# A change to a kernel

A Trainium2 kernel in raw Bass. Each change is traced through the code before it is run; then its result is given, and at the end why.

## The inputs

The reference program's inputs, by name, type and shape:

~~~text
x: float32 [2, 2048, 512]
ctx_1024: float32 [2, 128, 512]
mask_Bx1x1xS2_ik0: int32 [2, 1, 1, 128]
mask_1x1xSxS2_ik0: int32 [1, 1, 2048, 128]
g_xattn: float32 [1]
g_ffn: float32 [1]
L0_xattn_Wq: float32 [512, 512]
L0_xattn_bq: float32 [512]
L0_xattn_Wk: float32 [512, 512]
L0_xattn_bk: float32 [512]
L0_xattn_Wv: float32 [512, 512]
L0_xattn_bv: float32 [512]
L0_ffn_router: float32 [512, 8]
L0_ffn_experts_gate: float32 [8, 512, 256]
L0_ffn_experts_up: float32 [8, 512, 256]
L0_ffn_experts_down: float32 [8, 256, 512]
L0_ffn_shared_gate: float32 [512, 512]
L0_ffn_shared_up: float32 [512, 512]
L0_ffn_shared_down: float32 [512, 512]
~~~

## The kernel

This version passes the check below. Parts that the changes do not touch are left out, as marked.

~~~python
from contextlib import ExitStack
import concourse.bass as bass
import numpy as np
from concourse import mybir
F32, F16 = mybir.dt.float32, mybir.dt.float16
I32, U32 = mybir.dt.int32, mybir.dt.uint32
# ... lines 7 to 13 stand in the diff
H, D = 16, 32
NX, DX, DS, TOP = 8, 256, 512, 2
TOK = B * S
NT = TOK // P
EC = E // P
HG = H // EC
REGION = TOK
# ... lines 21 to 28 left out
TINY = 2.0 ** -100
EXPONENT = 0x7F800000
def build(nc, x, ctx_t, pad, sub, gates, wq_t, wk_t, wv_t, bq, bk, bv, router, w_gu, w_down, s_gu, s_down, out):
# ... lines 32 to 40 left out
    with ExitStack() as ctx:
        def sb(name, shape, dt=F32):
            return ctx.enter_context(nc.sbuf_tensor(name, shape, dt))
        def sems(names):
            return [ctx.enter_context(nc.semaphore(n)) for n in names.split()]
        bank = [ctx.enter_context(nc.psum_tensor(f"bank{i}", [P, 512], F32)) for i in range(8)]
        CH = 2048
        EXPERT_CHUNKS, SHARED_CHUNKS = NX * EC * 2 * DX // CH, EC * 2 * DS // CH
        CHUNKS = EXPERT_CHUNKS + SHARED_CHUNKS
        XD = DX // P * E
        DOWN_CHUNKS = NX * XD // CH
        ALL_CHUNKS = CHUNKS + DOWN_CHUNKS
        weights = sb("weights", [P, ALL_CHUNKS * CH])
        gu = weights[:, :].bitcast(F16)
        DOWN_AT = CHUNKS * 2 * CH
        def raw(i):
            return weights[:, bass.ds((i + 1) * CH, CH)]
        def halves(i):
            return [gu[:, bass.ds((2 * i + k) * CH, CH)] for k in range(2)]
# ... lines 60 to 65 left out
        ident = sb("ident", [P, P])
        ident16 = sb("ident16", [P, P], F16)
        before = sb("before", [P, P], F16)
        ones = sb("ones", [P, P], F16)
        pad_raw = sb("pad_raw", [P, B, T], I32)
        pad_bias = sb("pad_bias", [P, B, T])
        pad_keep = sb("pad_keep", [P, B, T])
        gate_raw = sb("gate_raw", [P, 2])
        gate = sb("gate", [P, 2])
        bq_s = sb("bq_s", [P, EC])
        bk_s = sb("bk_s", [P, EC])
# ... lines 77 to 84 stand in the diff
        region_at = sb("region_at", [P, NX])
        token_no = sb("token_no", [P, HALF, B], I32)
        step_at = sb("step_at", [P, NT])
        upto_e = sb("upto_e", [P, NX, NX])
        slot_no = sb("slot_no", [P, SLOTS])
        zeros_i = sb("zeros_i", [P, LISTS // P], I32)
        seen = sb("seen", [P, NX], F16)
        prob_all = sb("prob_all", [P, NT * TOP])
        row_list = sb("row_list", [P, NT * TOP])
        row_all = sb("row_all", [P, NT * TOP], U32)
        slot_row = sb("slot_row", [P, SLOTS], I32)
        slot_expert = sb("slot_expert", [P, SLOTS], I32)
        ARENA = 21 * 1024
        arena = sb("arena", [P, ARENA])
# ... lines 99 to 112 left out
        last_raw = arena[:, top[0] - 4 * E:top[0]]
# ... lines 114 to 182 left out
        f_h_lo = [carve(DS // 2).bitcast(F16) for _ in range(2)]
        f_top = carve(1)
        f_size = [carve(1) for _ in range(4)]
        f_scale = [carve(1) for _ in range(2)]
        f_back = [carve(1) for _ in range(4)]
        f_ht = carve(DS).bitcast(F16)
        f_c0, f_c1, f_c2 = carve(E), carve(E), carve(E)
# ... lines 190 to 196 stand in the diff
        id_here, xg_here = (sems(f"{n}0 {n}1 {n}2 {n}3") for n in ("id_here", "xg_here"))
# ... lines 198 to 205 stand in the diff
        s_done, max_done, shift_done, exp_done, pt_done, pt_ready, av_done, neg_done = sems(
            "s_done max_done shift_done exp_done pt_done pt_ready av_done neg_done")
        inv_done, attn_done = sems("inv_done0 inv_done1"), sems("attn_done0 attn_done1")
        x1_ready, ln2_stats, ln2_mv, ln2_eps, ln2_std, xn2_ready = sems(
            "x1_ready ln2_stats ln2_mv ln2_eps ln2_std xn2_ready")
        x2t_done, x2t_hi_ready, x2t_ready, logits_done, logit_max, logit_shift, r_exp_done, r_inv_done, r_top_done = sems(
            "x2t_done x2t_hi_ready x2t_ready logits_done logit_max logit_shift r_exp_done r_inv_done r_top_done")
        r_idx_done, first_done, chosen_done, rank_done, at_row_done, row_f_done, row_ready, tok_ready, seen_done, seen_zero = sems(
            "r_idx_done first_done chosen_done rank_done at_row_done row_f_done row_ready tok_ready seen_done seen_zero")
        pass1_over, counts_done, scale_step, plan_step, plan_ready = sems(
            "pass1_over counts_done scale_step plan_step plan_ready")
        gt_done, g_hi_ready, g_lo_ready, gu_done, g_act_ready, g_h_ready, g_top_done, g_size_done, g_scale_done, g_h_hi_done, g_h_lo_done, g_ht_done, g_ht_ready, gd_done, g_y_ready = sems(
            "gt_done g_hi_ready g_lo_ready gu_done g_act_ready g_h_ready g_top_done g_size_done g_scale_done g_h_hi_done g_h_lo_done g_ht_done g_ht_ready gd_done g_y_ready")
        f_idx_ready, fu_done, f_act_ready, f_h_ready, f_top_done, f_size_done, f_scale_done, f_h_hi_done, f_h_lo_done, f_ht_done, f_ht_ready, fd_done, f_c0_done, f_c1_done, f_c2_done, f_out_ready = sems(
# ... lines 220 to 232 left out
        def pipeline(eng, body, total, lag, span=2, beside=None, inside=None, head=0, start=0):
            head = max(head, lag + 2 + span - 1) // span
            def written_out(its):
                for it in its:
                    body(it // span, it % span)
                    if beside is not None:
                        beside(it)
            written_out(range(start, head * span))
            with eng.Fori(head, total // span) as J:
                for v in range(span):
                    body(J, v)
                    if inside is not None:
                        inside(J, v)
            written_out(range(total // span * span, total + lag))
# ... lines 247 to 249 left out
        LAG1, LAG2, LAG3, SPAN2 = 8, 4, 4, 4
        SPLIT_STEP = 1
        HEAD1 = 12
        peak_order = [i for pair in zip(range(CHUNKS), range(CHUNKS, ALL_CHUNKS)) for i in pair] + list(range(DOWN_CHUNKS, CHUNKS))
        PEAK_AT, peak_counts = 2, [2, 2, 2, 2, 2, 1, 1, 1, 1]
        def found_at(it):
# ... lines 256 to 261 stand in the diff
        def down_raw(i):
            return raw(i) if i < ALL_CHUNKS - 1 else last_raw
        w_gu_flat = w_gu.rearrange("p x c n -> p (x c n)")
        s_gu_flat = s_gu.rearrange("p c n -> p (c n)")
        w_down_flat = w_down.rearrange("p x c n -> p (x c n)")
        def chunk_src(i):
            if i >= CHUNKS:
                return w_down_flat[:, (i - CHUNKS) * CH:(i - CHUNKS + 1) * CH]
            n = EXPERT_CHUNKS
            return w_gu_flat[:, i * CH:(i + 1) * CH] if i < n else s_gu_flat[:, (i - n) * CH:(i - n + 1) * CH]
        assert NT // 2 - SPLIT_J == CHUNKS
        block = ctx.enter_context(nc.Block())
        @block.sync
        def _(sp):
            sp.dma_start(ctx_s, ctx_t).then_inc(kv_in, 16)
            sp.dma_start(wk_s, wk_t).then_inc(kv_in, 16)
            for dst, src in ((gate_raw[:, :], gates), (bq_s[:, :], bq), (bk_s[:, :], bk), (bv_s, bv),
                             (router_s[:, :, :], router), (pad_raw[:, :, :], pad)):
                sp.dma_start(dst, src).then_inc(small_in, 16)
            sp.dma_start(wq_raw, wq_t.rearrange("p c n -> p (c n)")).then_inc(wq_in, 16)
            sp.dma_start(wv_s, wv_t).then_inc(v_in, 16)
            def body(J, v):
                n, j, u = tile(J, v, 6)
                if live(n, NT):
                    sp.wait_ge(x1_ready, n + 1)
                    sp.dma_start(x1_dram[bass.ds(j * P + u * S, P), :], x1[u]).then_inc(x1_out[u], 16)
                n, j, u = tile(J, v, 7)
                if live(n, NT):
                    sp.wait_ge(xn2_ready, n + 1)
                    sp.dma_start(xn_dram[bass.ds(j * P + u * S, P), :], xn2[u]).then_inc(xn2_out[u], 16)
                    sp.wait_ge(x2t_ready, n + 1)
                    sp.dma_start(xt_dram[bass.ds(n, 1)].rearrange("a p d -> (a p) d"), x2t[u]).then_inc(x2t_out[u], 16)
                n, j, u = tile(J, v, 0)
                if live(n, NT):
                    need(sp, xn_ready, n - 1)
                    sp.dma_start(x_in[u], x_tiles[bass.ds(j + u * HALF, 1)].rearrange("a p d -> (a p) d")).then_inc(x_here[u], 16)
                    if u == 0:
                        need(sp, sub_set, j)
                        sp.dma_start(sub_raw, sub_tiles[bass.ds(j, 1)].rearrange("a p d -> (a p) d")).then_inc(sub_here, 16)
                n, j, u = tile(J, v, 4)
                if live(n, NT):
                    need(sp, x1_ready, n - 1)
                    sp.dma_start(x_res[u], x_tiles[bass.ds(j + u * HALF, 1)].rearrange("a p d -> (a p) d")).then_inc(res_here[u], 16)
# ... lines 305 to 311 stand in the diff
                sp.wait_ge(xn2_out[u], 16 * HALF)
                sp.wait_ge(x2t_out[u], 16 * HALF)
                sp.wait_ge(rows_out[u], 16 * TOP * HALF)
            sp.wait_ge(plan_ready, 1)
            sp.drain().then_inc(pass1_over, 1)
            sp.wait_ge(pass1_over, 5)
            def body2(J, v):
                s, j, u = tile(J, v, 0, 4, SPAN2)
                if live(s, SLOTS):
                    need(sp, xg_here[u], 16 * j)
                    r = sp.value_load(slot_row[0:1, bass.ds(s, 1)], min_val=0, max_val=LISTS - P)
                    sp.dma_start(id_in[u], list_dram[bass.ds(r, P), :]).then_inc(id_here[u], 16)
            def body3(J, v):
                n, j, u = tile(J, v, 0)
                if live(n, NT):
                    need(sp, fu_done, n - 1)
                    sp.dma_start(f_x[u], xt_dram[bass.ds(n, 1)].rearrange("a p d -> (a p) d")).then_inc(f_x_here[u], 16)
                n, j, u = tile(J, v, 2)
                if live(n, NT):
                    need(sp, f_out_ready, n - 1)
                    sp.dma_start(f_x1[u], x1_dram[bass.ds(j * P + u * S, P), :]).then_inc(f_x1_here[u], 16)
            def beside2(it):
                if it == 3:
                    sp.wait_ge(prep_lo, 1 + ALL_CHUNKS)
                    sp.dma_start(swd_raw, s_down.rearrange("p c n -> p (c n)")).then_inc(swd_in, 16)
                if it >= SLOTS:
                    body3((it - SLOTS) // 2, (it - SLOTS) % 2)
            pipeline(sp, body2, SLOTS, LAG2, SPAN2, beside=beside2)
            pipeline(sp, body3, NT, LAG3, start=LAG2)
        @block.gpsimd
        def _(pool):
            g = nc.gpsimd
            g.memset(ident[:, :], 0.0).then_inc(pool_set, 1)
            g.memset(ones[:, :], 1.0).then_inc(pool_set, 1)
# ... lines 346 to 352 stand in the diff
            g.affine_select(out=before[:, :], in_=ones[:, :], compare_op=ALU.is_gt, fill=0.0, base=0,
                            pattern=[[1, P]], channel_multiplier=-1).then_inc(const_set, 1)
            g.iota(expert_no[:, :], [[1, NX]], base=0, channel_multiplier=0, allow_small_or_imprecise_dtypes=True).then_inc(const_set, 1)
            g.iota(region_at[:, :], [[REGION, NX]], base=0, channel_multiplier=0, allow_small_or_imprecise_dtypes=True).then_inc(const_set, 1)
            g.iota(token_no[:, :, :], [[P, HALF], [S, B]], base=0, channel_multiplier=1).then_inc(const_set, 1)
            g.iota(step_at[:, :], [[P, NT]], base=0, channel_multiplier=0, allow_small_or_imprecise_dtypes=True).then_inc(const_set, 1)
            g.iota(slot_no[:, :], [[1, SLOTS]], base=0, channel_multiplier=0, allow_small_or_imprecise_dtypes=True).then_inc(const_set, 1)
            g.iota(upto_e[:, :, :], [[1, NX], [-1, NX]], base=0, channel_multiplier=0, allow_small_or_imprecise_dtypes=True).then_inc(const_set, 1)
            pool.wait_ge(small_in, 96)
            pool.wait_ge(const_set, 8)
            g.tensor_scalar(upto_e[:, :, :], upto_e[:, :, :], 0.0, None, ALU.is_ge).then_inc(const_set, 1)
# ... lines 364 to 371 stand in the diff
                def shift(k):
                    n, j, u = tile(J, v, 3)
                    if live(n, NT):
                        pool.wait_ge(max_done, group(n, k))
                        sc = score[u].rearrange("p (h t) -> p h t", h=H)[:, k * HG:(k + 1) * HG, :]
                        mx = peaks_of[u][:, k * HG:(k + 1) * HG].unsqueeze(2).to_broadcast([P, HG, T])
# ... lines 378 to 380 left out
                if live(n, NT):
                    if u == 0:
                        hold(pool, pool_passed, (sub_here, 16 * (j + 1)))
                        g.tensor_scalar(sub_bias, sub_raw, 0.0, MASKED, ALU.is_equal, ALU.mult).then_inc(sub_set, 1)
                    pool.wait_ge(sub_set, j + 1)
                    need(pool, max_done, group(n - 2, EC - 1))
                    g.tensor_tensor(mask_bias[u], sub_bias, pad_keep[:, u, :], ALU.mult).then_inc(mask_half, 1)
# ... lines 388 to 399 left out
                if live(n, NT):
# ... lines 401 to 405 left out
                    g.tensor_scalar(norm[u][:, 2:3], mv[u][:, 0:1], norm[u][:, 1:2], -1.0, ALU.mult, ALU.mult).then_inc(ln1_norm, 1)
                n, j, u = tile(J, v, 8)
                if live(n, NT):
                    need(pool, rows_out[u], 16 * TOP * j)
                    g.tensor_copy(tok_i[u], token_no[:, :, :].rearrange("p j b -> p (j b)")[:, bass.ds(n, 1)]).then_inc(tok_ready, 1)
                    hold(pool, pool_passed, (tok_ready, n + 1), (row_ready, n + 1))
# ... lines 412 to 422 stand in the diff
                s, j, u = tile(J, v, 0, 4, SPAN2)
                if live(s, SLOTS):
                    hold(pool, pool_passed, (gt_done, s - 3), (id_here[u], 16 * (j + 1)))
                    g.indirect_dma_start(xg[u], None, xn_dram, bass.IndirectOffsetOnAxis(ap=id_in[u], axis=0)).then_inc(xg_here[u], 16)
            def body3(J, v):
                n, j, u = tile(J, v, 1)
                if live(n, NT):
                    need(pool, f_y_here[u], 16 * TOP * j)
                    for k in range(TOP):
                        g.tensor_copy(f_idx[u][k], row_all[:, bass.ds(n * TOP + k, 1)]).then_inc(f_idx_ready, 1)
                    hold(pool, pool_passed, (f_idx_ready, n * TOP + TOP), (f_c2_done, n - 1))
# ... lines 434 to 442 stand in the diff
                if it >= SLOTS:
                    body3((it - SLOTS) // 2, (it - SLOTS) % 2)
            pipeline(pool, body2, SLOTS, LAG2, SPAN2, beside=beside2)
            pipeline(pool, body3, NT, LAG3, start=LAG2)
        @block.scalar
        def _(act):
            a = nc.scalar
            act.wait_ge(small_in, 96)
# ... lines 451 to 459 stand in the diff
                if live(n, NT):
                    act.wait_ge(xt_done, n + 1)
                    need(act, q_done, n)
                    a.activation(x_hi, bank[0][:, :], ACT.Copy, scale=X_SCALE).then_inc(hi_ready, 1)
                def take_probs(k):
                    n, j, u = tile(J, v, 4)
# ... lines 466 to 479 left out
                if live(n, NT):
                    act.wait_ge(logit_shift, n + 1)
                    need(act, r_idx_done, n)
                    a.activation(r_exp, bank[1][:, 0:NX], ACT.Exp, scale=w_back[:, 4:5], bias=logit_neg, accum_out=r_sum).then_inc(r_exp_done, 1)
# ... lines 484 to 506 left out
                if live(n, NT):
                    act.wait_ge(q_done, n + 1)
                    need(act, s_done, group(n - 2, EC - 1))
                    for c in range(EC):
                        last = a.activation(q_t[u][:, c * P:(c + 1) * P], bank[0][:, c * P:(c + 1) * P], ACT.Identity,
                                            scale=w_back[:, 0:1], bias=bq_s[:, c:c + 1])
                    last.then_inc(q_ready, 1)
            def beside(it):
                for i in found_at(it + 2):
                    if i >= CHUNKS:
                        act.dma_start(weights[:, i * CH:(i + 1) * CH], chunk_src(i)).then_inc(chunk_in[i], 16)
                        continue
                    if i == CHUNKS - 1:
                        act.wait_ge(peak_step, 2 * DOWN_CHUNKS)
# ... lines 521 to 534 stand in the diff
                    return
                i = J - SPLIT_J
                act.wait_ge(prep_lo, i + 1)
                a.activation(halves(i)[0], raw(i), ACT.Copy, scale=w_scale[:, 1:2]).then_inc(prep_hi, 1)
            pipeline(act, body, NT, LAG1, beside=beside, inside=inside, head=HEAD1)
            down_high(ALL_CHUNKS - 1)
            a.drain().then_inc(pass1_over, 1)
            act.wait_ge(pass1_over, 5)
            def body2(J, v):
# ... lines 544 to 549 left out
                if live(s, SLOTS):
                    act.wait_ge(g_y_ready, s + 1)
                    act.dma_start(y_dram[bass.ds(s * P, P), :], g_y[u]).then_inc(y_out[u], 16)
# ... lines 553 to 563 left out
                if live(s, SLOTS):
                    act.wait_ge(gu_done, s + 1)
                    need(act, g_h_ready, s - 1)
                    a.activation(g_act[u], bank[2 + u][:, 0:DX], ACT.Silu, scale=w_back[:, 1:2]).then_inc(g_act_ready, 1)
            def body3(J, v):
# ... lines 569 to 574 left out
                if live(n, NT):
                    act.wait_ge(f_out_ready, n + 1)
                    act.dma_start(out_tiles[bass.ds(j + u * HALF, 1)].rearrange("a p d -> (a p) d"), f_out[u]).then_inc(f_out_done[u], 16)
                n, j, u = tile(J, v, 2)
                if live(n, NT):
                    act.wait_ge(f_scale_done, n + 1)
                    need(act, f_ht_done, n - 1)
                    a.activation(f_h_hi[u], f_h[u], ACT.Copy, scale=f_scale[u]).then_inc(f_h_hi_done, 1)
                n, j, u = tile(J, v, 1)
                if live(n, NT):
                    act.wait_ge(fu_done, n + 1)
                    need(act, f_h_ready, n - 1)
# ... lines 587 to 593 stand in the diff
            pipeline(act, body2, SLOTS, LAG2, SPAN2, beside=beside2)
            pipeline(act, body3, NT, LAG3, start=LAG2)
            for u in range(2):
                act.wait_ge(f_out_done[u], 16 * HALF)
        @block.vector
# ... lines 599 to 626 stand in the diff
            d.scalar_tensor_tensor(wq[:, 1, :], wq_raw, w_scale[:, 0:1], wq[:, 0, :], ALU.mult, ALU.subtract).then_inc(prep_lo, 1)
            def keys_and_values():
                dve.wait_ge(small_in, 96)
                dve.wait_ge(kv_set, 1)
                for c in range(EC):
                    dve.wait_ge(kv_mm, 1)
                    for h in range(HG):
                        rows = slice(h * D, (h + 1) * D)
                        d.tensor_scalar(kbd[rows, :, c, h * T:(h + 1) * T], bank[c][rows, 0:B * T].rearrange("p (b t) -> p b t", b=B),
                                        bk_s[rows, c:c + 1], float(D) ** -0.5, ALU.add, ALU.mult)
                dve.wait_ge(kv_mm, 2)
# ... lines 638 to 640 left out
                last.then_inc(kv_set, 1)
            dve.wait_ge(gate_set, 2)
            dve.wait_ge(const_set, 11)
            dve.wait_ge(seen_zero, 1)
            def body(J, v):
# ... lines 646 to 655 left out
                def normalise(half, lag):
                    n, j, u = tile(J, v, lag)
                    if live(n, NT):
# ... lines 659 to 663 left out
                        d.tensor_tensor(attn[:, half * hs * D:(half + 1) * hs * D].rearrange("p (h d) -> p h d", h=hs), av[:, :, 0:D],
                                        inv.unsqueeze(2).to_broadcast([P, hs, D]), ALU.mult).then_inc(attn_done[half], 1)
# ... lines 666 to 670 left out
                if live(n, NT):
# ... lines 672 to 674 left out
                    d.tensor_scalar(xn2[u], x1[u], mv2[u][:, 0:1], norm2[u][:, 1:2], ALU.subtract, ALU.mult).then_inc(xn2_ready, 1)
                n, j, u = tile(J, v, 2)
                if live(n, NT):
                    dve.wait_ge(hi_ready, n + 1)
                    d.scalar_tensor_tensor(x_lo, bank[0][:, :], X_SCALE, x_hi, ALU.mult, ALU.subtract).then_inc(lo_ready, 1)
# ... lines 680 to 686 left out
                if live(n7, NT):
                    dve.wait_ge(logits_done, n7 + 1)
                    d.tensor_reduce(logit_top, bank[1][:, 0:NX], AX.X, ALU.max, negate=True).then_inc(logit_max, 1)
                    dve.wait_ge(logit_max, n7 + 1)
                    d.tensor_scalar(logit_neg, logit_top, w_back[:, 4:5], None, ALU.mult).then_inc(logit_shift, 1)
                maxima(1)
                normalise(1, 5)
                if live(n5, NT):
# ... lines 695 to 698 left out
                    d.scalar_tensor_tensor(x1[u5], attn, gate[:, 0:1], x_res[u5], ALU.mult, ALU.add).then_inc(x1_ready, 1)
# ... lines 700 to 709 left out
                if live(n, NT):
                    dve.wait_ge(max_done, group(n, EC - 1))
                    need(dve, exp_done, group(n - 1, EC - 1))
                    d.tensor_scalar(peaks_neg, peaks_of[u][:, H - HG:H], -1.0, None, ALU.mult).then_inc(neg_done, 1)
# ... lines 714 to 719 left out
                if live(n8, NT):
                    dve.wait_ge(at_row_done, n8 + 1)
                    d.tensor_tensor_reduce(junk[0], at_row, first[u8], 1.0, 0.0, ALU.mult, ALU.add, row_f[:, 0:1])
                    d.tensor_tensor_reduce(junk[1], at_row, second[u8], 1.0, 0.0, ALU.mult, ALU.add, row_f[:, 1:2]).then_inc(row_f_done, 1)
                if live(n7, NT):
# ... lines 725 to 728 left out
                    d.tensor_scalar(prob_all[:, bass.ds(n7 * TOP, TOP)], r_top[:, 0:TOP], r_inv, None, ALU.mult)
# ... lines 730 to 732 left out
                if live(n, NT):
                    dve.wait_ge(x2t_hi_ready, n + 1)
                    d.scalar_tensor_tensor(x2t[u][:, E:2 * E], bank[1][:, :], X_SCALE, x2t[u][:, 0:E], ALU.mult, ALU.subtract).then_inc(x2t_ready, 1)
# ... lines 736 to 738 left out
                if live(n8, NT):
# ... lines 740 to 742 left out
                    d.tensor_copy(row_list[:, bass.ds(n8 * TOP, TOP)], row_f)
# ... lines 744 to 747 left out
            def beside(it):
                def largest(i, w):
                    dve.wait_ge(chunk_in[i], 16)
                    d.tensor_reduce(peak[:, 1 + i:2 + i], w, AX.X, ALU.max, apply_absolute_value=True).then_inc(peak_step, 1)
                if it == 1:
                    keys_and_values()
                for i in found_at(it):
                    largest(i, raw(i) if i < CHUNKS else weights[:, i * CH:(i + 1) * CH])
                if it == PEAK_AT + len(peak_counts) - 1:
# ... lines 757 to 765 stand in the diff
                hi, lo = down_halves(i)
                dve.wait_ge(prep_hi, i + 2)
                d.scalar_tensor_tensor(lo, by_expert(down_raw(i)), w_scale[:, 2:3], hi, ALU.mult, ALU.subtract).then_inc(prep_lo, 1)
            def inside(J, v):
                if v != 1:
                    return
                i = J - SPLIT_J
                hi, lo = halves(i)
                dve.wait_ge(prep_hi, i + 2)
                d.scalar_tensor_tensor(lo, raw(i), w_scale[:, 1:2], hi, ALU.mult, ALU.subtract).then_inc(prep_lo, 1)
            pipeline(dve, body, NT, LAG1, beside=beside, inside=inside, head=HEAD1)
# ... lines 777 to 787 left out
            link(d.tensor_reduce(n_tiles, r3, AX.X, ALU.add))
            d.tensor_scalar(ahead, n_tiles, -float(P), float(REGION), ALU.mult, ALU.add)
            link(d.tensor_tensor(le, upto_e[:, :, :], n_tiles.unsqueeze(1).to_broadcast([P, NX, NX]), ALU.mult))
            link(d.tensor_reduce(upto, le, AX.X, ALU.add))
# ... lines 792 to 795 left out
            link(d.tensor_tensor(pn, p3, ahead.unsqueeze(1).to_broadcast([P, SLOTS, NX]), ALU.mult))
            link(d.tensor_reduce(row_sf, pn, AX.X, ALU.add))
            link(d.scalar_tensor_tensor(row_sf, slot_no[:, :], float(P), row_sf, ALU.mult, ALU.add))
            d.tensor_copy(slot_row[:, :], row_sf).then_inc(plan_ready, 1)
            link(d.tensor_reduce(expert_f, p3, AX.X, ALU.add))
# ... lines 801 to 805 left out
            link(d.tensor_tensor(l3, l3, ahead[:, 0:NX - 1].unsqueeze(1).to_broadcast([P, NT * TOP, NX - 1]), ALU.mult))
            link(d.tensor_reduce(row_slots, l3, AX.X, ALU.add))
            link(d.tensor_tensor(row_slots, row_list[:, :], row_slots, ALU.subtract))
            link(d.tensor_copy(row_all[:, :], row_slots))
            down_low(ALL_CHUNKS - 1)
            dve.wait_ge(pass1_over, 5)
            def body2(J, v):
                s, j, u = tile(J, v, 2, 2, SPAN2)
                if live(s, SLOTS):
                    dve.wait_ge(g_h_hi_done, s + 1)
                    need(dve, g_ht_done, s - 1)
                    d.scalar_tensor_tensor(g_h_lo[u], g_h[u], g_scale[u], g_h_hi[u], ALU.mult, ALU.subtract).then_inc(g_h_lo_done, 1)
                s, j, u = tile(J, v, 0, 2, SPAN2)
                if live(s, SLOTS):
                    dve.wait_ge(g_hi_ready, s + 1)
                    need(dve, gu_done, s - 1)
                    d.scalar_tensor_tensor(g_lo[u], bank[u][:, :], X_SCALE, g_hi[u], ALU.mult, ALU.subtract).then_inc(g_lo_ready, 1)
                s, j, u = tile(J, v, 3, 2, SPAN2)
                size = g_size[(v - 3) % 4]
                if live(s, SLOTS):
                    dve.wait_ge(gd_done, s + 1)
                    need(dve, y_out[u], 16 * j)
                    d.tensor_scalar(g_y[u], bank[6 + u][:, :], size, w_back[:, 2:3], ALU.mult, ALU.mult).then_inc(g_y_ready, 1)
                s, j, u = tile(J, v, 1, 2, SPAN2)
                size = g_size[(v - 1) % 4]
                if live(s, SLOTS):
                    dve.wait_ge(g_act_ready, s + 1)
                    need(dve, g_h_lo_done, s - 1)
                    d.scalar_tensor_tensor(g_h[u], bank[2 + u][:, DX:2 * DX], w_back[:, 1:2], g_act[u], ALU.mult, ALU.mult).then_inc(g_h_ready, 1)
                    dve.wait_ge(g_h_ready, s + 1)
                    d.tensor_reduce(g_top, g_h[u], AX.X, ALU.max, apply_absolute_value=True).then_inc(g_top_done, 1)
                    dve.wait_ge(g_top_done, s + 1)
                    d.tensor_scalar(size, g_top, TINY, 1.0 / H_TOP, ALU.max, ALU.mult).then_inc(g_size_done, 1)
                    dve.wait_ge(g_size_done, s + 1)
                    d.reciprocal(g_scale[u], size).then_inc(g_scale_done, 1)
            def body3(J, v):
                n, j, u = tile(J, v, 2)
                if live(n, NT):
                    dve.wait_ge(f_h_hi_done, n + 1)
                    need(dve, f_ht_done, n - 1)
                    d.scalar_tensor_tensor(f_h_lo[u], f_h[u], f_scale[u], f_h_hi[u], ALU.mult, ALU.subtract).then_inc(f_h_lo_done, 1)
                n, j, u = tile(J, v, 3)
                if live(n, NT):
                    dve.wait_ge(f_y_here[u], 16 * TOP * (j + 1))
                    d.tensor_scalar(f_c0, f_y[u][0], prob_all[:, bass.ds(n * TOP, 1)], None, ALU.mult).then_inc(f_c0_done, 1)
                    dve.wait_ge(fd_done, n + 1)
                    dve.wait_ge(f_c0_done, n + 1)
                    d.scalar_tensor_tensor(f_c1, bank[7][:, :], f_back[u], f_c0, ALU.mult, ALU.add).then_inc(f_c1_done, 1)
                    dve.wait_ge(f_c1_done, n + 1)
                    d.scalar_tensor_tensor(f_c2, f_y[u][1], prob_all[:, bass.ds(n * TOP + 1, 1)], f_c1, ALU.mult, ALU.add).then_inc(f_c2_done, 1)
# ... lines 856 to 858 left out
                    d.scalar_tensor_tensor(f_out[u], f_c2, gate[:, 1:2], f_x1[u], ALU.mult, ALU.add).then_inc(f_out_ready, 1)
                n, j, u = tile(J, v, 1)
                if live(n, NT):
                    dve.wait_ge(f_act_ready, n + 1)
                    need(dve, f_h_lo_done, n - 1)
                    d.scalar_tensor_tensor(f_h[u], bank[4 + u][:, :], w_back[:, 1:2], f_act[u], ALU.mult, ALU.mult).then_inc(f_h_ready, 1)
                    dve.wait_ge(f_h_ready, n + 1)
                    d.tensor_reduce(f_top, f_h[u], AX.X, ALU.max, apply_absolute_value=True).then_inc(f_top_done, 1)
                    dve.wait_ge(f_top_done, n + 1)
                    d.tensor_scalar(f_size[u], f_top, TINY, 1.0 / H_TOP, ALU.max, ALU.mult).then_inc(f_size_done, 1)
                    dve.wait_ge(f_size_done, n + 1)
                    d.tensor_scalar(f_back[u], f_size[u], w_back[:, 3:4], None, ALU.mult)
                    d.reciprocal(f_scale[u], f_size[u]).then_inc(f_scale_done, 1)
            def beside2(it):
# ... lines 873 to 880 stand in the diff
                if it >= SLOTS:
                    body3((it - SLOTS) // 2, (it - SLOTS) % 2)
            pipeline(dve, body2, SLOTS, LAG2, SPAN2, beside=beside2)
            pipeline(dve, body3, NT, LAG3, start=LAG2)
        @block.tensor
        def _(pe):
            t = nc.tensor
            def transposes(dst, src, count):
                for c in range(count):
                    last = t.transpose(dst[:, c * P:(c + 1) * P], src[:, c * P:(c + 1) * P],
                                       (ident16 if src.dtype == F16 else ident)[:, :])
                return last
            def split_product(dst, hi, lo, w_hi, w_lo, chunks=EC):
                for c in range(chunks):
                    rows = slice(c * P, (c + 1) * P)
                    t.matmul(dst, hi[:, rows], w_hi(c), start=(c == 0), stop=False)
# ... lines 897 to 902 stand in the diff
                    last = t.matmul(bank[co][:, 0:B * T], wk_s[:, ci, co * P:(co + 1) * P], ctx_s[:, ci, :],
                                    start=(ci == 0), stop=(ci == EC - 1))
            last.then_inc(kv_mm, 1)
            pe.wait_ge(v_in, 16)
            for b in range(B):
                for ci in range(EC):
                    last = t.matmul(bank[4 + b][:, :], ctx_s[:, ci, b * T:(b + 1) * T], wv_s[:, ci, :],
                                    start=(ci == 0), stop=(ci == EC - 1))
            last.then_inc(kv_mm, 1)
            pe.wait_ge(const_set, 11)
            pe.wait_ge(kv_set, 2)
            pe.wait_ge(prep_lo, 1)
            pe.wait_ge(router_lo, 1)
            def body(J, v):
                n, j, u = tile(J, v, 2)
                if live(n, NT):
                    pe.wait_ge(xn_ready, n + 1)
                    need(pe, q_ready, n)
                    transposes(bank[0], xn[u], EC).then_inc(xt_done, 1)
                def scores(k):
                    n, j, u = tile(J, v, 3)
                    if live(n, NT):
                        pe.wait_ge(q_ready, n + 1)
# ... lines 926 to 934 left out
                def mix_values(k):
                    n, j, u = tile(J, v, 4)
                    if live(n, NT):
# ... lines 938 to 940 left out
                        for h in range(HG):
                            at = (k % 2 * HG + h) * (D + 1)
                            last = t.matmul(bank[6 + half][:, at:at + D + 1], probs_t[k % 2][:, h * P:(h + 1) * P],
                                            vaug[:, u, k * HG + h, :], start=True, stop=True)
                        last.then_inc(av_done, 1)
                def queries(chunks):
                    n, j, u = tile(J, v, 2)
                    if live(n, NT):
                        pe.wait_ge(lo_ready, n + 1)
                        for co in chunks:
                            dst = bank[0][:, co * P:(co + 1) * P]
                            for ci in range(EC):
                                at = ci * E + co * P
                                xs = slice(ci * P, (ci + 1) * P)
                                t.matmul(dst, wq[:, 0, at:at + P], x_hi[:, xs], start=(ci == 0), stop=False)
                                t.matmul(dst, wq[:, 0, at:at + P], x_lo[:, xs], start=False, stop=False)
                                last = t.matmul(dst, wq[:, 1, at:at + P], x_hi[:, xs], start=False, stop=(ci == EC - 1))
# ... lines 958 to 984 left out
                    pe.wait_ge(chosen_done, n + 1)
                    need(pe, seen_done, n)
                    ranks = bank[1][:, RANK_AT:RANK_AT + NX]
                    t.matmul(ranks, before[:, :], chosen[u], start=True, stop=False)
                    t.matmul(ranks, ones[:, :], seen[:, :], start=False, stop=True).then_inc(rank_done, 1)
                if live(n6, NT):
# ... lines 991 to 997 stand in the diff
            t.drain().then_inc(pass1_over, 1)
            pe.wait_ge(pass1_over, 5)
            pe.wait_ge(prep_lo, 1 + CHUNKS)
            pe.wait_ge(plan_ready, 2)
            def body2(J, v):
                s, j, u = tile(J, v, 3, 2, SPAN2)
# ... lines 1004 to 1015 left out
                if live(s, SLOTS):
                    e = pe.value_load(slot_expert[0:1, bass.ds(s, 1)], min_val=0, max_val=NX - 1)
# ... lines 1018 to 1020 left out
                    split_product(bank[2 + u][:, :], g_hi[u], g_lo[u],
                                  lambda c: gu[:, bass.ds(e * (2 * CH) + c * w, w)],
                                  lambda c: gu[:, bass.ds(e * (2 * CH) + (CH + c * w), w)]).then_inc(gu_done, 1)
                s, j, u = tile(J, v, 3, 2, SPAN2)
                if live(s, SLOTS):
                    e = pe.value_load(slot_expert[0:1, bass.ds(s, 1)], min_val=0, max_val=NX - 1)
                    pe.wait_ge(g_ht_ready, s + 1)
                    need(pe, g_y_ready, s - 1)
                    if isinstance(s, int) and s == 0:
                        pe.wait_ge(prep_lo, 1 + ALL_CHUNKS)
                    split_product(bank[6 + u][:, :], g_ht[:, 0:DX], g_ht[:, DX:2 * DX],
                                  lambda c: gu[:, bass.ds(e * (2 * XD) + (DOWN_AT + c * E), E)],
                                  lambda c: gu[:, bass.ds(e * (2 * XD) + (DOWN_AT + XD + c * E), E)], DX // P).then_inc(gd_done, 1)
            def shared(c, part, half):
                at = (2 * c + part) * DS
                return gu[:, bass.ds((2 * (EXPERT_CHUNKS + at // CH) + half) * CH + at % CH, DS)]
            def body3(J, v):
# ... lines 1038 to 1049 left out
                        last = split_product(bank[2 + 2 * part + u][:, :], f_x[u][:, 0:E], f_x[u][:, E:2 * E],
                                             lambda c: shared(c, part, 0), lambda c: shared(c, part, 1))
                    last.then_inc(fu_done, 1)
                n, j, u = tile(J, v, 3)
                if live(n, NT):
                    pe.wait_ge(f_ht_ready, n + 1)
                    need(pe, f_c1_done, n)
# ... lines 1057 to 1062 stand in the diff
                    pe.wait_ge(g_ht_ready, SLOTS)
                if it == SLOTS + 3:
                    pe.wait_ge(g_y_ready, SLOTS)
                    pe.wait_ge(prep_lo, 2 + ALL_CHUNKS)
                if it >= SLOTS:
                    body3((it - SLOTS) // 2, (it - SLOTS) % 2)
            pipeline(pe, body2, SLOTS, LAG2, SPAN2, beside=beside2)
            pipeline(pe, body3, NT, LAG3, start=LAG2)
# ... lines 1071 to 1106 left out
~~~

## The check

Each version is built for the chip and then run in the instruction-level simulator with its race detector on. The run must end, and the outputs must be finite and agree with the reference within bounds. A version can fail by a data race, a semaphore race, a deadlock, NaN or inf, wrong values, a read of memory that it has not written, or a refusal by the build. The simulator fills memory that was never written with NaN and refuses most reads of bytes that still belong to an earlier tile.

## Change 1, to the kernel above

~~~diff
--- before.py
+++ after.py
@@ -7,7 +7,6 @@
 ALU = mybir.AluOpType
 ACT = mybir.ActivationFunctionType
 AX = mybir.AxisListType
-RMAX = bass.bass_isa.ReduceOp.max
 P = 128
 B, S, E = 2, 2048, 512
 T = 128
@@ -77,8 +76,10 @@
         router_s = sb("router_s", [P, EC, NX])
         router_w = sb("router_w", [P, 2, EC, NX], F16)
         half_power = sb("half_power", [P, 1])
-        peak = sb("peak", [P, 20])
-        peak_all = sb("peak_all", [P, 5])
+        peak = sb("peak", [P, P])
+        peak_top = sb("peak_top", [P, 1])
+        peak_diag = sb("peak_diag", [P, P])
+        ones_f = sb("ones_f", [P, P])
         w_scale = sb("w_scale", [P, 5])
         w_back = sb("w_back", [P, 5])
         expert_no = sb("expert_no", [P, NX])
@@ -190,7 +191,6 @@
         f_out = [carve(E) for _ in range(2)]
         small_in, kv_in, v_in, wq_in, swd_in = sems("small_in kv_in v_in wq_in swd_in")
         chunk_in = sems(" ".join(f"chunk_in{i}" for i in range(ALL_CHUNKS)))
-        again_in = sems(" ".join(f"again_in{i}" for i in range(DOWN_CHUNKS)))
         x_here, res_here, xn2_out, x2t_out, x1_out, rows_out = (
             sems(f"{n}0 {n}1") for n in ("x_here", "res_here", "xn2_out", "x2t_out", "x1_out", "rows_out"))
         sub_here, list_zero = sems("sub_here list_zero")
@@ -198,8 +198,8 @@
         y_out = sems("y_out0 y_out1")
         f_x_here, f_x1_here, f_y_here, f_out_done = (sems(f"{n}0 {n}1") for n in ("f_x_here", "f_x1_here", "f_y_here", "f_out_done"))
         dve_passed, pool_passed, peak_step = sems("dve_passed pool_passed peak_step")
-        const_set, pool_set, peak_set, scale_set, prep_hi, prep_lo, kv_mm, kv_set, gate_set, router_hi, router_lo = sems(
-            "const_set pool_set peak_set scale_set prep_hi prep_lo kv_mm kv_set gate_set router_hi router_lo")
+        const_set, pool_set, peak_set, peak_moved, diag_ready, scale_set, prep_hi, prep_lo, kv_mm, kv_set, gate_set, router_hi, router_lo = sems(
+            "const_set pool_set peak_set peak_moved diag_ready scale_set prep_hi prep_lo kv_mm kv_set gate_set router_hi router_lo")
         ln1_stats, ln1_mv, ln1_eps, ln1_std, ln1_norm, xn_ready = sems("ln1_stats ln1_mv ln1_eps ln1_std ln1_norm xn_ready")
         xt_done, hi_ready, lo_ready, q_done, q_ready = sems("xt_done hi_ready lo_ready q_done q_ready")
         sub_set, mask_half, mask_set = sems("sub_set mask_half mask_set")
@@ -256,6 +256,7 @@
             k = it - PEAK_AT
             return peak_order[sum(peak_counts[:max(k, 0)]):sum(peak_counts[:max(k + 1, 0)])]
         SPLIT_J = HEAD1 // 2
+        SPREAD_IT = HEAD1 - 1
         def split_beside(it):
             k = it - NT
             return range(CHUNKS + k * SPLIT_STEP, CHUNKS + min((k + 1) * SPLIT_STEP, DOWN_CHUNKS - 1)) if k >= 0 else []
@@ -305,7 +306,7 @@
             def beside(it):
                 if it == NT + 1:
                     sp.wait_ge(xt_done, NT)
-                    sp.dma_start(last_raw, chunk_src(ALL_CHUNKS - 1)).then_inc(again_in[-1], 16)
+                    sp.dma_start(last_raw, chunk_src(ALL_CHUNKS - 1)).then_inc(chunk_in[-1], 16)
             pipeline(sp, body, NT, LAG1, beside=beside, head=HEAD1)
             for u in range(2):
                 sp.wait_ge(x1_out[u], 16 * HALF)
@@ -346,7 +347,9 @@
             g.memset(half_power[:, :], -0.5).then_inc(pool_set, 1)
             g.memset(zeros_i[:, :], 0).then_inc(pool_set, 1)
             g.memset(seen[:, :], 0.0).then_inc(seen_zero, 1)
-            pool.wait_ge(pool_set, 4)
+            g.memset(ones_f[:, :], 1.0).then_inc(pool_set, 1)
+            g.memset(peak[:, :], 0.0).then_inc(pool_set, 1)
+            pool.wait_ge(pool_set, 6)
             pool.dma_start(list_dram.rearrange("(p n) a -> p (n a)", p=P), zeros_i[:, :]).then_inc(list_zero, 16)
             g.affine_select(out=ident[:, :], in_=ident[:, :], compare_op=ALU.not_equal, fill=1.0, base=0,
                             pattern=[[-1, P]], channel_multiplier=1).then_inc(const_set, 1)
@@ -364,8 +367,6 @@
             g.tensor_scalar(pad_bias[:, :, :], pad_raw[:, :, :], 0.0, MASKED, ALU.is_equal, ALU.mult).then_inc(const_set, 1)
             pool.wait_ge(const_set, 10)
             g.tensor_scalar(pad_keep[:, :, :], pad_bias[:, :, :], 0.0, None, ALU.is_equal).then_inc(const_set, 1)
-            pool.wait_ge(peak_set, 1)
-            g.partition_all_reduce(peak_all[:, 0:5:4], peak[:, 0:20:19], P, RMAX).then_inc(scale_set, 1)
             pool.wait_ge(const_set, 11)
             pool.wait_ge(list_zero, 16)
             def body(J, v):
@@ -412,11 +413,7 @@
                     for k in range(TOP):
                         g.indirect_dma_start(list_dram, bass.IndirectOffsetOnAxis(ap=row_i[u][:, k:k + 1], axis=0),
                                              tok_i[u], None).then_inc(rows_out[u], 16)
-            def beside(it):
-                if it == CHUNKS:
-                    pool.wait_ge(peak_set, 2)
-                    g.partition_all_reduce(peak_all[:, 1:3], peak[:, 16:18], P, RMAX).then_inc(scale_set, 1)
-            pipeline(pool, body, NT, LAG1, beside=beside, head=HEAD1)
+            pipeline(pool, body, NT, LAG1, head=HEAD1)
             g.drain().then_inc(pass1_over, 1)
             pool.wait_ge(pass1_over, 5)
             def body2(J, v):
@@ -434,9 +431,6 @@
                     for k in range(TOP):
                         g.indirect_dma_start(f_y[u][k], None, y_dram, bass.IndirectOffsetOnAxis(ap=f_idx[u][k], axis=0)).then_inc(f_y_here[u], 16)
             def beside2(it):
-                if it == 2:
-                    pool.wait_ge(peak_set, 3)
-                    g.partition_all_reduce(peak_all[:, 3:4], peak[:, 18:19], P, RMAX).then_inc(scale_set, 1)
                 if it == SLOTS + 1:
                     for u in range(2):
                         pool.wait_ge(y_out[u], 16 * ((SLOTS + 1 - u) // 2))
@@ -451,9 +445,9 @@
             a.activation(gate[:, :], gate_raw[:, :], ACT.Tanh).then_inc(gate_set, 1)
             act.wait_ge(const_set, 1)
             a.activation(ident16[:, :], ident[:, :], ACT.Copy).then_inc(gate_set, 1)
-            act.wait_ge(scale_set, 3)
+            act.wait_ge(scale_set, 1)
             a.activation(wq[:, 0, :], wq_raw, ACT.Copy, scale=w_scale[:, 0:1]).then_inc(prep_hi, 1)
-            act.wait_ge(scale_set, 5)
+            act.wait_ge(scale_set, 2)
             a.activation(router_w[:, 0], router_s[:, :, :], ACT.Copy, scale=w_scale[:, 4:5]).then_inc(router_hi, 1)
             def body(J, v):
                 n, j, u = tile(J, v, 2)
@@ -521,14 +515,14 @@
                     act.dma_start(raw(i), chunk_src(i)).then_inc(chunk_in[i], 16)
                 if it == CHUNKS:
                     for i in range(CHUNKS, ALL_CHUNKS - 1):
-                        act.dma_start(raw(i), chunk_src(i)).then_inc(again_in[i - CHUNKS], 16)
+                        act.dma_start(raw(i), chunk_src(i)).then_inc(chunk_in[i], 16)
                 if it == HEAD1 - 1:
-                    act.wait_ge(scale_set, 10)
+                    act.wait_ge(scale_set, 4)
                 for i in split_beside(it):
                     down_high(i)
             def down_high(i):
                 act.wait_ge(prep_lo, i + 1)
-                act.wait_ge(again_in[i - CHUNKS], 16)
+                act.wait_ge(chunk_in[i], 32)
                 a.activation(down_halves(i)[0], by_expert(down_raw(i)), ACT.Copy, scale=w_scale[:, 2:3]).then_inc(prep_hi, 1)
             def inside(J, v):
                 if v != 0:
@@ -587,7 +581,7 @@
                     a.activation(f_act[u], bank[2 + u][:, :], ACT.Silu, scale=w_back[:, 1:2]).then_inc(f_act_ready, 1)
             def beside2(it):
                 if it == 4:
-                    act.wait_ge(scale_set, 13)
+                    act.wait_ge(scale_set, 5)
                     a.activation(swd[:, 0, :], swd_raw, ACT.Copy, scale=w_scale[:, 3:4]).then_inc(prep_hi, 1)
                 if it >= SLOTS:
                     body3((it - SLOTS) // 2, (it - SLOTS) % 2)
@@ -599,28 +593,40 @@
         def _(dve):
             d = nc.vector
             d.memset(kbd, 0.0).then_inc(kv_set, 1)
+            dve.wait_ge(pool_set, 6)
             d.memset(vaug[:, :, :, D:D + 1], 1.0)
             dve.wait_ge(wq_in, 16)
             d.tensor_reduce(peak[:, 0:1], wq_raw, AX.X, ALU.max, apply_absolute_value=True)
             dve.wait_ge(small_in, 96)
             d.tensor_reduce(peak[:, 19:20], router_s[:, :, :].rearrange("p c n -> p (c n)"), AX.X, ALU.max, apply_absolute_value=True).then_inc(peak_set, 1)
-            scales = [0]
-            def scale_of(i, at):
-                dve.wait_ge(scale_set, at)
-                d.tensor_scalar(w_back[:, i:i + 1], peak_all[:, i:i + 1], TINY, None, ALU.max).then_inc(scale_set, 1)
-                dve.wait_ge(scale_set, at + 1)
+            scales, scaled = [0], [0]
+            SPREAD_AT = 256
+            def spread_peaks(b, k):
+                dve.wait_ge(peak_moved, 2 * k - 1)
+                d.tensor_reduce(peak_top[:, :], bank[b][:, 0:P], AX.X, ALU.max).then_inc(scale_step, 1)
+                scales[0] += 1
+                dve.wait_ge(scale_step, scales[0])
+                d.tensor_scalar(peak_diag[:, :], ident[:, :], peak_top[:, :], None, ALU.mult).then_inc(diag_ready, 1)
+                dve.wait_ge(peak_moved, 2 * k)
+            def scale_of(i, b, col):
+                d.tensor_scalar(w_back[:, i:i + 1], bank[b][:, SPREAD_AT + col:SPREAD_AT + col + 1], TINY, None, ALU.max).then_inc(scale_step, 1)
+                scales[0] += 1
+                dve.wait_ge(scale_step, scales[0])
                 bits = w_back[:, i:i + 1].bitcast(I32)
                 d.tensor_scalar(bits, bits, EXPONENT, None, ALU.bitwise_and).then_inc(scale_step, 1)
                 scales[0] += 1
-                dve.wait_ge(scale_step, 2 * scales[0] - 1)
+                dve.wait_ge(scale_step, scales[0])
                 d.reciprocal(w_scale[:, i:i + 1], w_back[:, i:i + 1]).then_inc(scale_step, 1)
-                dve.wait_ge(scale_step, 2 * scales[0])
+                scales[0] += 1
+                dve.wait_ge(scale_step, scales[0])
                 back = 1.0 / W_TOP if i in (2, 3) else 1.0 / (W_TOP * X_SCALE)
                 d.tensor_scalar(w_back[:, i:i + 1], w_back[:, i:i + 1], back, None, ALU.mult)
                 d.tensor_scalar(w_scale[:, i:i + 1], w_scale[:, i:i + 1], W_TOP, None, ALU.mult).then_inc(scale_set, 1)
-                dve.wait_ge(scale_set, at + 2)
-            scale_of(0, 1)
-            scale_of(4, 3)
+                scaled[0] += 1
+                dve.wait_ge(scale_set, scaled[0])
+            spread_peaks(6, 1)
+            scale_of(0, 6, 0)
+            scale_of(4, 6, 19)
             dve.wait_ge(router_hi, 1)
             d.scalar_tensor_tensor(router_w[:, 1], router_s[:, :, :], w_scale[:, 4:5], router_w[:, 0], ALU.mult, ALU.subtract).then_inc(router_lo, 1)
             dve.wait_ge(prep_hi, 1)
@@ -757,9 +763,10 @@
                     dve.wait_ge(peak_step, ALL_CHUNKS)
                     d.tensor_reduce(peak[:, 16:17], peak[:, 1:1 + CHUNKS], AX.X, ALU.max)
                     d.tensor_reduce(peak[:, 17:18], peak[:, 1 + CHUNKS:1 + ALL_CHUNKS], AX.X, ALU.max).then_inc(peak_set, 1)
-                if it == HEAD1 - 1:
-                    scale_of(1, 6)
-                    scale_of(2, 8)
+                if it == SPREAD_IT:
+                    spread_peaks(0, 2)
+                    scale_of(1, 0, 16)
+                    scale_of(2, 0, 17)
                 for i in split_beside(it):
                     down_low(i)
             def down_low(i):
@@ -873,8 +880,9 @@
                 if it == 1:
                     dve.wait_ge(swd_in, 16)
                     d.tensor_reduce(peak[:, 18:19], swd_raw, AX.X, ALU.max, apply_absolute_value=True).then_inc(peak_set, 1)
-                if it == 3:
-                    scale_of(3, 11)
+                if it == 2:
+                    spread_peaks(4, 3)
+                    scale_of(3, 4, 18)
                 if it == 5:
                     dve.wait_ge(prep_hi, 2 + ALL_CHUNKS)
                     d.scalar_tensor_tensor(swd[:, 1, :], swd_raw, w_scale[:, 3:4], swd[:, 0, :], ALU.mult, ALU.subtract).then_inc(prep_lo, 1)
@@ -897,6 +905,14 @@
                     t.matmul(dst, hi[:, rows], w_lo(c), start=False, stop=False)
                     last = t.matmul(dst, lo[:, rows], w_hi(c), start=False, stop=(c == chunks - 1))
                 return last
+            def turn_peaks(b, k):
+                pe.wait_ge(peak_set, k)
+                t.transpose(bank[b][:, 0:P], peak[:, :], ident[:, :]).then_inc(peak_moved, 1)
+                pe.wait_ge(diag_ready, k)
+                t.matmul(bank[b][:, 256:256 + P], ones_f[:, :], peak_diag[:, :], start=True, stop=True).then_inc(peak_moved, 1)
+            pe.wait_ge(const_set, 1)
+            pe.wait_ge(pool_set, 6)
+            turn_peaks(6, 1)
             pe.wait_ge(kv_in, 32)
             for co in range(EC):
                 for ci in range(EC):
@@ -991,7 +1007,12 @@
                     last = split_product(bank[1][:, 0:NX], x2t[u6][:, 0:E], x2t[u6][:, E:2 * E],
                                          lambda c: router_w[:, 0, c, :], lambda c: router_w[:, 1, c, :])
                     last.then_inc(logits_done, 1)
-            pipeline(pe, body, NT, LAG1, head=HEAD1)
+            def beside(it):
+                if it == SPREAD_IT:
+                    pe.wait_ge(q_ready, it - 1)
+                    turn_peaks(0, 2)
+                    pe.wait_ge(scale_set, 4)
+            pipeline(pe, body, NT, LAG1, beside=beside, head=HEAD1)
             pe.wait_ge(seen_done, NT)
             pe.wait_ge(q_ready, NT)
             t.matmul(bank[0][:, 0:NX], ones[:, :], seen[:, :], start=True, stop=True).then_inc(counts_done, 1)
@@ -1057,6 +1078,8 @@
                     split_product(bank[7][:, :], f_ht[:, 0:DS], f_ht[:, DS:2 * DS],
                                   lambda c: swd[:, 0, c * E:(c + 1) * E], lambda c: swd[:, 1, c * E:(c + 1) * E], DS // P).then_inc(fd_done, 1)
             def beside2(it):
+                if it == 2:
+                    turn_peaks(4, 3)
                 if it == SLOTS + 1:
                     pe.wait_ge(g_h_ready, SLOTS)
                 if it == SLOTS + 2:
~~~

### Trace

1. Hunks in order.
- `RMAX` is dropped.
- `peak` grows to [P, P]; `peak_top`, `peak_diag` and `ones_f` are new; `peak_all` goes.
- `again_in` goes. `peak_moved` and `diag_ready` arrive.
- `SPREAD_IT` = 11.
- SP's `last_raw` load increments `chunk_in[-1]`.
- Pool gains memsets of `ones_f` and `peak`, and waits `pool_set` 6.
- Pool's three `partition_all_reduce` calls and their waits go.
- ACT waits `scale_set` 1, 2, 4, 5; its reloads increment `chunk_in[i]`; `down_high` waits 32.
- DVE gains `spread_peaks`; `scale_of` reads PSUM columns; calls use banks 6, 0, 4.
- PE gains `turn_peaks` at the start, in `beside` (it 11) and in `beside2` (it 2).

2. Sizes. EC = 4, EXPERT_CHUNKS = 8·4·2·256/2048 = 8, SHARED_CHUNKS = 2, CHUNKS = 10, XD = 1024, DOWN_CHUNKS = 4, ALL_CHUNKS = 14, NT = 32. `peak_order` is 0,10,1,11,2,12,3,13,4..9; DVE reduces them at it 2..10.

3. Space. weights take 114688 bytes and arena 86016, together 200704. ident, ident16, before and ones add 1280 (201984). The three pads add 3072 if each is 1024 (205056). Gate and bias tiles add 48, router tiles and half_power 260 (205364). zeros_i adds about 1152, seen and the three row tiles 784, the slot tiles 576: near 210.3 KB. The Trainium skill's SBUF page gives about 208 KiB usable, 212992. Roughly 2.6 KB remains. SLOTS and LISTS are in left-out lines, as are lines 60 to 65, so this rests on the estimate; it fits.

4. Who fills `peak`? `g.memset(peak[:, :], 0.0)` is the sixth `pool_set` increment (ident, ones, half_power, zeros_i, ones_f, peak). DVE's `dve.wait_ge(pool_set, 6)` precedes its writes to columns 0 and 19, so no write can be erased and column 15 and those from 20 up are zero. PE also waits `pool_set` 6 and `const_set` 1, the latter the `ident` select. DVE itself never waits for `const_set` before reading `ident` in `peak_diag`. It does wait `peak_moved` 1, raised by a PE transpose issued after the `const_set` wait. That closes it.

5. Arithmetic. The fp32 transpose puts column c of `peak` on partition c; the reduce gives its maximum over the 128 original partitions. `ident * peak_top` is diagonal, and `ones_f.T @ diag` gives `peak_top[j]` in every row at column 256+j. Output is 128 columns, inside the 512-column bank, fp32 into PSUM. Operands are SBUF for PE and one PSUM tensor for DVE: legal. The matmul has `start=True`, and no other group is open in the bank. A rounding would alter only a power of two used consistently in `w_scale` and `w_back`.

6. Handshake, k = 1, 2, 3. PE: `peak_set` k, transpose → `peak_moved` 2k-1, `diag_ready` k, matmul → 2k. DVE waits 2k-1, reduces, waits `scale_step`, writes the diagonal, waits 2k. So PE's second write to the bank comes after DVE's read has completed: no collision inside the exchange. `peak_diag` for k+1 is written after `peak_moved` 2k, so after PE read the old one. The transpose reads all of `peak`, yet DVE's `largest` writes columns 1..14 from it 2 on. `peak_moved` 1 was waited on before that. Column 18 is written after `peak_moved` 4. Closed.

7. Counters. `scales[0]` advances once per `scale_step` increment: one in `spread_peaks`, three in `scale_of`. `scaled` is 1 for scale 0, 2 for 4, 3 for 1, 4 for 2, 5 for 3. ACT's 1, 2, 4, 5 and PE's 4 match. Each of these semaphores has one producing engine, so no wait is met by an alternative increment.

8. `chunk_in` used twice. Could the second increment reach a wait for 16? For chunk 10..12, ACT reloads at it 10. At it 8 it passed `act.wait_ge(peak_step, 2 * DOWN_CHUNKS)` = 8, which covers 0,10,1,11,2,12,3,13, so DVE's waits for 16 on those chunks are already behind. Chunk 13 is reloaded by SP at it 33 after `xt_done` 32, which needs tile 30's `q_ready`, behind `lo_ready` from DVE far past it 5. The first load has landed in each case, so the DMA page's warning on two loads in flight sharing a semaphore does not apply. `chunk_in[i]` 32 can mean only both loads.

9. Bank 6, k = 1. The next PE writes are K and V into banks 0..5. Bank 6 returns in `mix_values`, after `pe.wait_ge(router_lo, 1)`, which DVE raises after both `scale_of` calls. Ordered.

10. Bank 0, k = 2. Body 11 on PE handles n = 9 at lag 2; `pe.wait_ge(q_ready, it - 1)` is 10, meaning ACT has drained tile 9 from bank 0; DVE's `x_lo` read precedes `q_done`. After the exchange `pe.wait_ge(scale_set, 4)` keeps PE from tile 10's transposes until DVE's reads end. Does it deadlock? ACT's beside 11 waits `scale_set` 4, after its body 11. The tile line for `q_ready` is left out; the count it-1 and PE's `need(pe, q_ready, n)` fit lag 2, so ACT raises 10 before its wait. DVE raised `peak_set` 2 at it 10 and needs only PE. it 11 is in the written part, range(0, 12), on all engines. No cycle shows.

11. Bank 4, k = 3. `head` = 9//4 = 2, so it 0..7 are written out and it 2 runs. `peak_set` 3 comes at DVE's it 1 after `swd_in`. SP issues that load at it 3, reached with `xg_here` needs of 0 for s = 0..3 and `prep_lo` 15, raised before DVE's phase two. No cycle with PE. ACT waits `scale_set` 5 at it 4, DVE raises it at it 2.

12. PE does not wait for `scale_set` after this exchange. Does PE rewrite bank 4 while DVE reads column 274? Printed phase-two banks are u, 2+u and 6+u; bank 4 appears at `bank[2 + 2 * part + u]`, first at SLOTS or later, long after. The target of the `g_h` transposes is in lines 1004 to 1015, left out. If it were bank 4 for s = 0 at it 3, `g_h_lo_done` 1 would be met before `spread_peaks` and a collision would follow. No printed line puts it there. Earlier users of bank 4 end before `pass1_over` 5.

13. Removed Pool work. Pool no longer reads `peak`; `peak_set` is now waited on only by PE, and no Pool increment of `scale_set` remains that anyone counts. `pool_set` has grown only at the end, so a smaller count still means the same memsets.

14. Weighing. Counts, values, `chunk_in` reuse and the bank 6 hand-over close on printed lines. The riskiest new access is DVE's read of bank 4 without a later PE wait; among printed PE writes only `bank[2 + 2 * part + u]` reuses that bank, after SLOTS, and it is ordered. A pass is forecast, with a race on the unseen bank of the `g_h` transposes as the leftover risk.

Verdict before the run: it passes the check (chance of passing: 78 in 100).

### Result

The version passed the check. It also gave the right result on a Trainium2 chip.

## Why change 1 passed

A near version deadlocked:

~~~text
DeadlockException: Deadlock detected!
simulate(): machine quiescent with 20 timeline(s) still parked — deadlock:
  Core 0: PE waits for DVE, DVE waits for ACT, ACT waits for PE.
  The program has branches, so an instruction said to be still to come may never run.
  Core 0: PE is stuck at I-6729 (Matmult, kernel.py:912): diag_ready (Sem158) is 2 and must be >= 3. DVE I-4007 (TensorScalarPtr, kernel.py:609) would add 1, but comes 10 instructions after I-3989, where DVE is stuck.
  Core 0: DVE is stuck at I-3989 (TensorScalarPtr, kernel.py:824): g_h_hi_done (
~~~

From that version to this one:

~~~diff
--- before.py
+++ after.py
@@ -881,5 +881,5 @@
                     dve.wait_ge(swd_in, 16)
                     d.tensor_reduce(peak[:, 18:19], swd_raw, AX.X, ALU.max, apply_absolute_value=True).then_inc(peak_set, 1)
-                if it == 3:
+                if it == 2:
                     spread_peaks(4, 3)
                     scale_of(3, 4, 18)
~~~

The place that broke in the near version is the third exchange, inside which PE blocks. In `turn_peaks(4, 3)` the line `pe.wait_ge(diag_ready, k)` sits in PE's `beside2` under `if it == 2:`. Only DVE's `peak_diag` multiply can raise it.

`pipeline` issues `body` before `beside`. With DVE's call at `if it == 3:`, DVE must first finish its body for it 3. That starts with `dve.wait_ge(g_h_hi_done, s + 1)`, s = 1 by the lag of 2. The message shows this loop: PE stuck with `diag_ready` 2 of 3, DVE stuck at I-3989 on `g_h_hi_done`, and I-4007, which would raise it, 10 instructions later. ACT closes it by waiting for PE. Which ACT wait that is the cut message does not show; likely one for a PE product issued after the blocked exchange.

DVE's `if it == 2:` matches PE's. DVE enters the exchange after its it 2 body, before the it 3 wait, and the run shows that body does not need the later PE work. The deciding rule comes from the code and the message: an in-order engine that blocks must not wait for a partner placed behind work that needs it. The version passed in simulation and gave the right result on the chip.

The trace in hindsight. The forecast was right. No step's conclusion is false here, though the "never" of step 4 holds only for the first exchange: `dve.wait_ge(const_set, 11)` stands before the other two. Step 11 decided the case but only partly: it closes "No cycle with PE" on the `swd_in` load and `peak_set` 3, and does not compare DVE's body waits before its `beside2` with the PE work behind `turn_peaks`. The near version breaks just there. Recounted: 14 chunks, `scale_set` up to 5, head 2 giving it 0..7, and the space sum of 210320 bytes hold as the trace forms them. Steps 3, 10 and 12 rest on left-out lines. The pass settles the space doubt of step 3, the bank 0 doubt of step 10 and, in the simulator, the bank 4 doubt of step 12; the chip result shows only right values.

To carry over. When a change adds a blocking exchange between two engines inside a software pipeline, list each engine's body waits issued before its side of the exchange, and check that none needs work the partner, directly or through a third engine, issues after it.
